# A change to a kernel

A Trainium2 kernel in raw Bass. Each change is traced through the code before it is run; then its result is given, and at the end why.

## The inputs

From the reference program:

~~~python
kernel_name = 'mk_adj_ffn_d1_adj_r2_26b363'
_drawn_inputs = setup_inputs
def setup_inputs(seed: int=0):
    np.random.seed(seed)
    _w = jnp.asarray
    def _rec_inputs():
        import jax
        import jax.numpy as jnp
        _gk = jax.random.key(seed)
        x = -0.0005207 + 1.001 * jax.random.normal(jax.random.fold_in(_gk, 1), (32, 256, 256), jnp.float32)
        _a = jax.random.bernoulli(jax.random.fold_in(_gk, 2), 0.015625, (32, 256, 256))
        adj = _a.astype(jnp.int32)
        return (x, adj)
    x, adj = _rec_inputs()
    def _L0_gnn_setup():
        import jax, jax.numpy as jnp
        import numpy as np
        NEG_INF = -1e+30
        NEG_SLOPE = 0.2
        key = jax.random.key(seed)
        k1, k2, k3, k4, k5 = jax.random.split(key, 5)
        B, N, D, H = (2, 1024, 256, 8)
        k = D // H
        return {'x': jax.random.normal(k1, (B, N, D), dtype=jnp.float32), 'A': jax.random.randint(k2, (B, N, N), 0, 2, dtype=jnp.int32), 'W_proj': jax.random.normal(k3, (D, D), dtype=jnp.float32) * (1.0 / np.sqrt(D)), 'W_att': jax.random.normal(k4, (H, 2 * k), dtype=jnp.float32) * (1.0 / np.sqrt(2 * k)), 'b_att': jax.random.normal(k5, (H,), dtype=jnp.float32) * 0.01}
    _L0_gnn_all = _L0_gnn_setup()
    _L0_gnn_in = {k: v for k, v in _L0_gnn_all.items() if k in ('W_proj', 'W_att', 'b_att')}
    del _L0_gnn_all
    def _L0_ffn_setup():
        import jax, jax.numpy as jnp
        import numpy as np
        B, C, IN_LEN, OUT_LEN, E, TOP_K, N_I = (1, 4096, 256, 256, 8, 2, 16)
        key = jax.random.key(seed)
        ks = jax.random.split(key, 8)
        w = lambda k, shape, sc=0.02: jax.random.normal(k, shape, dtype=jnp.float32) * sc
        return {'x': jax.random.normal(ks[0], (B, C, IN_LEN), dtype=jnp.float32), 'Ins_tk': jax.random.normal(ks[1], (B, N_I, OUT_LEN), dtype=jnp.float32), 'gate_w': w(ks[2], (IN_LEN, E)), 'expert_w': w(ks[3], (E, IN_LEN, OUT_LEN)), 'expert_b': jnp.zeros((E, OUT_LEN), dtype=jnp.float32), 'gamma_w': w(ks[4], (E, OUT_LEN)), 'beta_w': w(ks[5], (E, OUT_LEN, OUT_LEN)), 'rmod_w': w(ks[6], (OUT_LEN, E))}
    _L0_ffn_all = _L0_ffn_setup()
    _L0_ffn_in = {k: v for k, v in _L0_ffn_all.items() if k in ('Ins_tk', 'gate_w', 'expert_w', 'expert_b', 'gamma_w', 'beta_w', 'rmod_w')}
    del _L0_ffn_all
    return {'x': x, 'adj': adj, 'L0_gnn_W_proj': _L0_gnn_in['W_proj'], 'L0_gnn_W_att': _L0_gnn_in['W_att'], 'L0_gnn_b_att': _L0_gnn_in['b_att'], 'L0_ffn_Ins_tk': _L0_ffn_in['Ins_tk'], 'L0_ffn_gate_w': _L0_ffn_in['gate_w'], 'L0_ffn_expert_w': _L0_ffn_in['expert_w'], 'L0_ffn_expert_b': _L0_ffn_in['expert_b'], 'L0_ffn_gamma_w': _L0_ffn_in['gamma_w'], 'L0_ffn_beta_w': _L0_ffn_in['beta_w'], 'L0_ffn_rmod_w': _L0_ffn_in['rmod_w']}
def setup_inputs(seed=0):
    import zlib
    import numpy as np
    out = dict(_drawn_inputs(seed))
    spreads = {'L0_ffn_expert_b': (0.0, 0.8)}
    factors = {'L0_gnn_b_att': 22.269,
     'L0_ffn_Ins_tk': 2.781,
     'L0_ffn_gate_w': 3.451,
     'L0_ffn_expert_w': 8.0,
     'L0_ffn_gamma_w': 8.0,
     'L0_ffn_beta_w': 2.882,
     'L0_ffn_rmod_w': 6.505}
    for name, (base, spread) in spreads.items():
        noise = np.random.default_rng([zlib.crc32(name.encode()), seed]).standard_normal(out[name].shape)
        drawn = base * np.exp(spread * noise) if base else spread * noise
        out[name] = jnp.asarray(drawn.astype(out[name].dtype))
    for name, factor in factors.items():
        out[name] = (out[name] * factor).astype(out[name].dtype)
    return out
~~~

## The kernel

This version passes the check below. Parts that the changes do not touch are left out, as marked.

~~~python
from contextlib import ExitStack
import concourse.bass as bass
from concourse import mybir
F32 = mybir.dt.float32
F32R = mybir.dt.float32r
BF16 = mybir.dt.bfloat16
I32 = mybir.dt.int32
ALU = mybir.AluOpType
ACT = mybir.ActivationFunctionType
AX = mybir.AxisListType
P = 128
EPS = 1e-5
SLOPE = 0.2
MASKED = -1e30
SENTINEL = -3e38
BOUND = 30.0
AR = 2
RING = 8
PARTS = 3
LAG = 5
FILL = 4
def program(nc, x, adj, W_proj, W_att, b_att, ins_tk, gate_w, expert_w, expert_b, gamma_t, beta_w, rmod_w, out):
    G, N, D = x.shape
    H, two_k = W_att.shape
    KH = two_k // 2
    E = gate_w.shape[1]
    NI = ins_tk.shape[1]
    T = N // P
    K = D // P
    HA = 2 * H
    X1 = KH + 1
    assert T == 2 and K == 2 and H * KH == D and D == N and E == 8 and G % 2 == 0
    row_dram = nc.dram_tensor("row_dram", [2, H * N], F32, kind="Internal").ap()
    with ExitStack() as ctx:
        def sb(name, shape, dt=F32):
            return ctx.enter_context(nc.sbuf_tensor(name, shape, dt))
        def bank(name, n=1):
            return ctx.enter_context(nc.psum_tensor(name, [P, 512] if n == 1 else [P, n, 512], F32))
        def sem(name):
            return ctx.enter_context(nc.semaphore(name))
        x_all = sb("x_all", [P, G, T, D])
# ... lines 42 to 46 left out
        ident = sb("ident", [P, P])
# ... lines 48 to 60 left out
        Q = big[:, :, :, :].rearrange("p k e d -> p (k e d)").bitcast(BF16).rearrange("p (b u h i) -> p b u h i", b=2, u=T, h=H)
# ... lines 62 to 70 left out
        insm = sb("insm", [P, K])
        gam_all = sb("gam_all", [P, E])
        gam_col = sb("gam_col", [E, 1])
        rgam = sb("rgam", [P, E])
        expb = sb("expb", [E, D])
        eye = sb("eye", [P, E, E])
        insd = sb("insd", [P, K, E, 3, E])
        gamd = sb("gamd", [E, 3, E])
# ... lines 79 to 83 left out
        V = Vr[0:E, :]
        stats = sb("stats", [P, T, 6])
        mv = sb("mv", [P, T, 2])
        vare = sb("vare", [P, T])
        mhalf = sb("mhalf", [P, T])
        rstd = sb("rstd", [P, T])
# ... lines 90 to 148 left out
        bT, bX, bS = bank("bT"), bank("bX"), bank("bS")
        bR = bank("bR", 2)
        bE = [bank(f"bE{i}") for i in range(3)]
        pT, pA, pB, pC = bT, bX, bS, bR[:, 0]
        pE = [bR[:, 1], *bE]
        names = """id_zero id_one eye16 consts w_in att_in small_in exp_in beta_in watt_prod watt_sum wp_hi wp_lo
            insm_mm insm_sb mod_mm mod_sb diag gate_hi gate_lo exp_scaled exp_hi exp_lo bet_mm v_raw v_hi v_lo v_sel v_sb
            wsq_d wsq_mm bnd_max bnd_ok flag_d x_in adj_in"""
        fast_names = """a_stats a_mv a_var a_rstd a_xn a_xT a_hi a_lo a_xp a_ev a_src a_beta a_mb a_mT a_mneg a_rT a_row
            row_out abc_in b_q b_thr b_t b_rho b_xe b_p0 b_r b_p1 b_p2 b_sum b_S b_Sb
            r_mm r_t0 r_n r_e r_ds r_rd r_o r_z r_x1
            c_stats c_mv c_var c_rstd c_xn c_xT c_hi c_lo c_lT c_lTs c_lb c_lg c_m8 c_vals c_lgm c_rep c_sel c_ex c_sum
            c_rec c_es c_cmb c_ch c_cl c_c3 c_cT c_cTs
            d_mm d_dve d_act d_link d_pool f_fin f_out"""
        slow_names = """stats_d mv_d vare_d rstd_d xn_d xT_mm xTh_d xTl_d xp_mm xh_d asrc_d adst_d mask1 mask2
            bc_mm vmax_d top1 top2 t_d l_d prob_d pT_mm pT_d o_mm rrow_d att_d x1_d
            fstats_d fmv_d fvare_d frstd_d fxn_d fxT_mm fxTh_d fxTl_d lg_mm lg_d m8_d vals_d rep_d sel_d nmx_d ex_d
            rex_d cmb_d cT_mm cT_d v_mm base_d e_mm e_acc out_d"""
        s = {n: sem(n) for n in (names + " " + fast_names).split()}
        s.update(zip(slow_names.split(), (s[n] for n in fast_names.split())))
        assert len(slow_names.split()) <= len(fast_names.split())
        def held(eng, name, value, const=("id_one", 2)):
            if isinstance(value, int):
                eng.wait_ge(s[name], value)
            else:
                register = eng.to_reg(value)
                eng.wait_ge(s[const[0]], const[1])
                eng.wait_ge(s[name], register)
        def fast_path(eng):
            eng.wait_ge(s["flag_d"], 1)
            return eng.value_load(flag[0:1, 0:1], min_val=0, max_val=1)
        def iterations(eng, body, end=G):
            def graphs(it):
                return [it - i if 0 <= it - i < G else None for i in range(LAG + 1)]
            for it in range(LAG + 1):
                body(it % 2, *graphs(it))
            with eng.Fori(LAG + 1, end, 2) as it:
                body(0, *(it - i for i in range(LAG + 1)))
                body(1, *(it + 1 - i for i in range(LAG + 1)))
            for it in range(end, G + LAG):
                body(it % 2, *graphs(it))
        def following(a):
            return None if a is None or (isinstance(a, int) and a + 1 == G) else a + 1
        block = ctx.enter_context(nc.Block())
        @block.sync
        def _(sp):
            def load_x(g, slot):
                sp.dma_start(x_all[:, slot], x[g].rearrange("(p t) d -> p t d", t=T)).then_inc(s["x_in"], 16)
            def load_adj(g, slot):
                sp.dma_start(adj_ring[:, slot], adj[g].rearrange("(p t) n -> p t n", t=T)).then_inc(s["adj_in"], 16)
            sp.dma_start(Wp[:, :, 0:D], W_proj.rearrange("(k p) o -> p k o", p=P)).then_inc(s["w_in"], 16)
            sp.dma_start(Watt[:, :, :, :].rearrange("p h c k -> p (h c k)"),
                         W_att.rearrange("h k -> (h k)").partition_broadcast(P)).then_inc(s["att_in"], 16)
            sp.dma_start(batt[:, :], b_att.partition_broadcast(P)).then_inc(s["att_in"], 16)
            load_x(0, 0)
            load_adj(0, 0)
            load_x(1, 1)
            sp.dma_start(insr[:, :], ins_tk[0]).then_inc(s["small_in"], 16)
            sp.dma_start(gate[:, :, :], gate_w.rearrange("(k p) e -> p k e", p=P)).then_inc(s["small_in"], 16)
            sp.dma_start(rmod[:, :, :], rmod_w.rearrange("(k p) e -> p k e", p=P)).then_inc(s["small_in"], 16)
            sp.dma_start(gammaT[:, :, :], gamma_t.rearrange("(k p) e -> p k e", p=P)).then_inc(s["small_in"], 16)
            sp.dma_start(expb[:, :], expert_b).then_inc(s["small_in"], 16)
            for k in range(K):
                sp.dma_start(big[:, k], expert_w[:, k * P:(k + 1) * P].rearrange("e p d -> p e d")).then_inc(s["exp_in"], 16)
            for k in range(K):
                sp.dma_start(beta_sb[:, k], beta_w[:, k * P:(k + 1) * P].rearrange("e p d -> p e d")).then_inc(s["beta_in"], 16)
            def body(par, a, b, r, c, d, f):
                if a is not None and not (isinstance(a, int) and a + 2 >= G):
                    sp.wait_ge(s["x_in"], (a + 2) * 16)
                    load_x(a + 2, (a + 2) % RING)
                if a is not None and not (isinstance(a, int) and a + 1 == G):
                    sp.wait_ge(s["adj_in"], (a + 1) * 16)
                    if not isinstance(a, int) or a >= 1:
                        sp.wait_ge(s["a_mb"], a)
                    load_adj(a + 1, 1 - par)
                if a is not None:
                    sp.wait_ge(s["a_row"], a + 1)
                    sp.dma_start(row_dram[par].rearrange("(h i) -> h i", h=H), arow[:, :]).then_inc(s["row_out"], 16)
                    sp.wait_ge(s["row_out"], (a + 1) * 16)
                    sp.dma_start(abc[:, par], row_dram[par].partition_broadcast(P)).then_inc(s["abc_in"], 16)
                if f is not None:
                    sp.wait_ge(s["f_fin"], f + 1)
                    sp.dma_start(out[f].rearrange("(p t) d -> p t d", t=T), acc2[:, 1 - par]).then_inc(s["f_out"], 16)
            with sp.If(fast_path(sp) == 1):
                iterations(sp, body, G - 4)
                sp.wait_ge(s["f_out"], G * 16)
            with sp.Else():
                sp.sem_inc(s["out_d"], 16)
                sp.wait_ge(s["bet_mm"], 1)
                for first, last in ((1, AR), (AR, G)):
                    with sp.Fori(first, last) as g:
                        if first == AR:
                            sp.wait_ge(s["x_in"], g * 16)
                            load_x(g, g)
                        sp.wait_ge(s["w_in"], 16)
                        sp.wait_ge(s["adj_in"], g * 16)
                        if first == AR:
                            sp.wait_ge(s["mask1"], (g - AR + 1) * T)
                        load_adj(g, g % AR)
                with sp.Fori(0, G) as g:
                    sp.wait_ge(s["e_acc"], (g + 1) * T * E)
                    sp.dma_start(out[g].rearrange("(p t) d -> p t d", t=T), acc[:, :, :]).then_inc(s["out_d"], 16)
                sp.wait_ge(s["out_d"], (G + 1) * 16)
        @block.gpsimd
        def _(pool):
# ... lines 254 to 264 left out
            pool.affine_select(out=ident[:, :], in_=ident[:, :], compare_op=ALU.not_equal, fill=1.0, base=0,
                               pattern=[[-1, P]], channel_multiplier=1).then_inc(s["id_one"], 1)
            pool.affine_select(out=eye[:, :, :], in_=eye[:, :, :], compare_op=ALU.not_equal, fill=1.0, base=0,
                               pattern=[[1, E], [-1, E]], channel_multiplier=0).then_inc(s["id_one"], 1)
            pool.affine_select(out=rowsel[:, 0:1], in_=rowsel[:, 0:1], compare_op=ALU.is_gt, fill=0.0, base=2 * E,
                               pattern=[[0, 1]], channel_multiplier=-1).then_inc(s["id_one"], 1)
            pool.affine_select(out=rowsel[:, 1:2], in_=rowsel[:, 1:2], compare_op=ALU.is_ge, fill=0.0, base=-2 * E,
                               pattern=[[0, 1]], channel_multiplier=1).then_inc(s["id_one"], 1)
            pool.wait_ge(s["id_one"], 4)
            pool.tensor_copy(ident16[:, :], ident[:, :]).then_inc(s["eye16"], 1)
            def rsqrt(pre, g, m, v, o):
                held(pool, pre + "_mv", (g + 1) * T)
                pool.tensor_scalar(v[:, :], m[:, :, 1], EPS, 1.0, ALU.add, ALU.mult).then_inc(s[pre + "_var"], 1)
                pool.wait_ge(s[pre + "_var"], g + 1)
                pool.tensor_tensor(o[:, :], v[:, :], mhalf[:, :], ALU.pow).then_inc(s[pre + "_rstd"], 1)
            def expert_scaled():
                pool.wait_ge(s["exp_in"], 16 * K)
                pool.wait_ge(s["mod_sb"], 3)
                for half in range(2):
                    es = slice(half * E // 2, (half + 1) * E // 2)
                    pool.tensor_tensor(big[:, :, es, :], big[:, :, es, :],
                                       gam_all[:, es].unsqueeze(1).unsqueeze(3).broadcast_to([P, K, E // 2, D]), ALU.mult).then_inc(s["exp_scaled"], 1)
            def fold(t, g, q):
                y = ybuf[:, 2 * t:2 * t + 2]
                pool.wait_ge(s["d_act"], g * 4 + 3 + t)
                pool.tensor_tensor(y[:, 0], y[:, 0], y[:, 1], ALU.add).then_inc(s["d_pool"], 1)
                pool.wait_ge(s["d_pool"], g * 4 + 2 * t + 1)
                pool.tensor_tensor(yfold[:, q, t, :], y[:, 0, 0, :], y[:, 0, 1, :], ALU.add).then_inc(s["d_pool"], 1)
            def body(par, a, b, r, c, d, f):
                other = 1 - par
                xe_t = xe[:, :, :, :, :].rearrange("p t h c k -> p t (h c k)")
                def weighed():
                    pool.wait_ge(s["a_ev"], (b + 1) * T)
                    pool.wait_ge(s["a_beta"], b + 1)
                    if not (isinstance(b, int) and b == 0):
                        pool.wait_ge(s["b_p2"], b)
                    pool.tensor_tensor(xe[:, :, :, :, :].rearrange("p t h c k -> p (t h) c k"),
                                       xh1[:, other].rearrange("p t h k -> p (t h) k").unsqueeze(2).broadcast_to([P, T * H, 2, X1]),
                                       beta2[:, :, :, :].rearrange("p t h c -> p (t h) c").unsqueeze(3).broadcast_to([P, T * H, 2, X1]),
                                       ALU.mult).then_inc(s["b_xe"], 1)
                def quotient(t):
                    pool.wait_ge(s["r_rd"], r * T + t + 1)
                    pool.tensor_tensor(oo[:, t, :].rearrange("p (h k) -> p h k", h=H), nn[:, t, :, 0:KH],
                                       rden[:, t, :].unsqueeze(2).broadcast_to([P, H, KH]), ALU.mult).then_inc(s["r_o"], 1)
                if b is not None:
                    weighed()
                if c is not None:
                    rsqrt("c", c, mv2, vare2, rstd2)
                if f is not None:
                    fold(1, f, other)
                if r is not None:
                    quotient(0)
                if b is not None:
                    pool.wait_ge(s["b_p0"], b + 1)
                    pool.tensor_tensor(xe_t, xe_t, xp[:, other, :, 0, :], ALU.subtract).then_inc(s["b_r"], 1)
                    if not (isinstance(b, int) and b == 0):
                        pool.wait_ge(s["b_S"], b)
                    pool.tensor_tensor(xsum[:, :, :], xh1[:, other, 0, :, 0:KH], xh1[:, other, 1, :, 0:KH], ALU.add).then_inc(s["b_sum"], 1)
                if b is not None:
                    pool.wait_ge(s["b_p1"], b + 1)
                    pool.tensor_tensor(xp[:, other, :, 2, :], xe_t, xp[:, other, :, 1, :], ALU.subtract).then_inc(s["b_p2"], 1)
                if r is not None:
                    quotient(1)
                if d is not None:
                    fold(0, d, par)
                if following(a) is not None:
                    if a is not None:
                        pool.wait_ge(s["a_xn"], (a + 1) * T)
                    rsqrt("a", following(a), mv, vare, rstd)
            with pool.If(fast_path(pool) == 1):
                rsqrt("a", 0, mv, vare, rstd)
                expert_scaled()
                iterations(pool, body, G - 2)
            with pool.Else():
                expert_scaled()
                with pool.Fori(0, G) as g:
                    mv_done = pool.to_reg((g + 1) * T)
                    pool.wait_ge(s["id_zero"], 2)
                    pool.wait_ge(s["mv_d"], mv_done)
                    pool.tensor_scalar(vare[:, :], mv[:, :, 1], EPS, None, ALU.add).then_inc(s["vare_d"], 1)
                    pool.wait_ge(s["vare_d"], g + 1)
                    pool.tensor_tensor(rstd[:, :], vare[:, :], mhalf[:, :], ALU.pow).then_inc(s["rstd_d"], 1)
                with pool.Fori(0, G) as g:
                    mv_done = pool.to_reg((g + 1) * T)
                    pool.wait_ge(s["id_zero"], 2)
                    pool.wait_ge(s["fmv_d"], mv_done)
                    pool.tensor_scalar(vare[:, :], mv[:, :, 1], EPS, None, ALU.add).then_inc(s["fvare_d"], 1)
                    pool.wait_ge(s["fvare_d"], g + 1)
                    pool.tensor_tensor(rstd[:, :], vare[:, :], mhalf[:, :], ALU.pow).then_inc(s["frstd_d"], 1)
        @block.scalar
        def _(act):
            act.preload_act_table(ACT.Exp)
            def expert_upper():
                for half in range(2):
                    es = slice(half * E // 2, (half + 1) * E // 2)
                    act.wait_ge(s["exp_scaled"], half + 1)
                    for k in range(K):
                        ins = act.activation(Weh[:, k, es, :].rearrange("p e d -> p (e d)"),
                                             big[:, k, es, :].rearrange("p e d -> p (e d)"), ACT.Copy)
                    ins.then_inc(s["exp_hi"], 1)
            def body(par, a, b, r, c, d, f):
                other = 1 - par
                def scaled(k, y):
                    if d is None:
                        return
                    q, t = (k - 1) // T, (k - 1) % T
                    act.wait_ge(s["d_mm"], d * 9 + k + 1)
                    act.wait_ge(s["c_cmb"], d + 1)
                    if not (isinstance(d, int) and d == 0):
                        act.wait_ge(s["d_pool"], (d - 1) * 4 + 2 * (t + 1))
                    for i in range(2):
                        ins = act.activation(ybuf[:, y, i, :], bE[k % 3][:, i * D:(i + 1) * D], ACT.Copy,
                                             scale=cmb2[:, par, t, 2 * q + i:2 * q + i + 1])
                    ins.then_inc(s["d_act"], 1)
                def evacuate(t):
                    act.wait_ge(s["a_xp"], a * T + t + 1)
                    act.activation(xh1[:, par, t, :, 0:KH], bX[:, 0:D].rearrange("p (h k) -> p h k", h=H), ACT.Copy)
                    act.activation(ab[:, par, t, :], bX[:, D:D + HA], ACT.Copy).then_inc(s["a_ev"], 1)
                def part(i, ready):
                    act.wait_ge(s[ready], b + 1)
                    act.activation(xp[:, other, :, i, :], xe[:, :, :, :, :].rearrange("p t h c k -> p t (h c k)"),
                                   ACT.Copy).then_inc(s[f"b_p{i}"], 1)
# ... lines 387 to 473 left out
                        act.wait_ge(s["nmx_d"], g * T + t + 1)
                        act.activation(ex[:, t, :], lg[:, t, 0:E], ACT.Exp, bias=nmx[:, t:t + 1], accum_out=exs[:, t:t + 1]).then_inc(s["ex_d"], 1)
                    act.wait_ge(s["cT_mm"], g + 1)
                    act.activation(cT[:, :, :].rearrange("e t n -> e (t n)"), pB[0:E, 0:N], ACT.Copy).then_inc(s["cT_d"], 1)
        @block.vector
        def _(dve):
            dve.wait_ge(s["w_in"], 16)
            dve.wait_ge(s["att_in"], 32)
            n = 0
            for k in range(K):
                for c in range(2):
                    if n:
                        dve.wait_ge(s["watt_sum"], n)
                    dve.tensor_tensor(wprod[:, :, :], Wp[:, k, 0:D].rearrange("p (h k) -> p h k", h=H), Watt[:, :, c, :],
                                      ALU.mult).then_inc(s["watt_prod"], 1)
                    n += 1
                    dve.wait_ge(s["watt_prod"], n)
                    dve.tensor_reduce(Wp[:, k, D + c * H:D + (c + 1) * H], wprod[:, :, :], AX.X, ALU.add).then_inc(s["watt_sum"], 1)
            dve.wait_ge(s["watt_sum"], n)
            dve.tensor_tensor(wsq[:, :, :], Wp[:, :, D:D + HA], Wp[:, :, D:D + HA], ALU.mult).then_inc(s["wsq_d"], 1)
            dve.tensor_copy(Wph[:, :, :], Wp[:, :, :]).then_inc(s["wp_hi"], 1)
            dve.wait_ge(s["wp_hi"], 1)
# ... lines 496 to 502 left out
            dve.wait_ge(s["bnd_ok"], 2)
            dve.tensor_tensor(flag[:, :], bnd[:, 2:3], bnd[:, 3:4], ALU.mult).then_inc(s["flag_d"], 1)
            dve.wait_ge(s["small_in"], 16 * 5)
            dve.tensor_copy(gateh[:, :, :], gate[:, :, :]).then_inc(s["gate_hi"], 1)
            dve.wait_ge(s["gate_hi"], 1)
            dve.tensor_tensor(gatel[:, :, :], gate[:, :, :], gateh[:, :, :].bitcast(F32), ALU.subtract).then_inc(s["gate_lo"], 1)
            dve.wait_ge(s["insm_mm"], 1)
            dve.tensor_copy(insm[:, :], bS[:, 0:K]).then_inc(s["insm_sb"], 1)
            dve.wait_ge(s["mod_mm"], 1)
            dve.tensor_copy(gam_all[:, :], bS[:, 16:16 + E]).then_inc(s["mod_sb"], 1)
            dve.tensor_copy(rgam[:, :], bS[:, 32:32 + E]).then_inc(s["mod_sb"], 1)
            dve.tensor_copy(gam_col[:, :], bS[0:E, 48:49]).then_inc(s["mod_sb"], 1)
            dve.wait_ge(s["mod_sb"], 3)
            dve.wait_ge(s["id_one"], 4)
            for k in range(K):
                dve.tensor_scalar(insd[:, k], eye[:, :, :].unsqueeze(2).broadcast_to([P, E, 3, E]), insm[:, k:k + 1], None,
                                  ALU.mult).then_inc(s["diag"], 1)
            dve.tensor_scalar(gamd[:, :, :], ident[0:E, 0:E].unsqueeze(1).broadcast_to([E, 3, E]), gam_col[:, 0:1], None,
                              ALU.mult).then_inc(s["diag"], 1)
            def expert_lower(half):
                es = slice(half * E // 2, (half + 1) * E // 2)
                dve.wait_ge(s["exp_hi"], half + 1)
                dve.tensor_tensor(Wel[:, :, es, :], big[:, :, es, :], Weh[:, :, es, :].bitcast(F32), ALU.subtract).then_inc(s["exp_lo"], 1)
            def v_rows():
                dve.wait_ge(s["bet_mm"], 1)
                dve.tensor_copy(Vr[:, :], bE[0][0:3 * E, 0:D]).then_inc(s["v_raw"], 1)
                dve.wait_ge(s["v_raw"], 1)
                dve.tensor_copy(Vh[:, :], Vr[:, :]).then_inc(s["v_hi"], 1)
                dve.wait_ge(s["v_hi"], 1)
                dve.tensor_tensor(Vl[:, :], Vr[:, :], Vh[:, :].bitcast(F32), ALU.subtract).then_inc(s["v_lo"], 1)
                dve.wait_ge(s["v_lo"], 1)
                dve.tensor_scalar(Vl[:, :], Vl[:, :], rowsel[:, 1:2], None, ALU.mult).then_inc(s["v_sel"], 1)
                dve.wait_ge(s["v_sel"], 1)
                dve.scalar_tensor_tensor(V3[:, :], Vh[:, :].bitcast(F32), rowsel[:, 0:1], Vl[:, :], ALU.mult, ALU.add).then_inc(s["v_sb"], 1)
            def moments(t, g, ready, rows, st, pre):
                held(dve, ready, rows)
                dve.bn_stats(st[:, t, :], x_all[:, g % RING, t, :]).then_inc(s[pre + "_stats"], 1)
            def mean_variance(g, st, m, pre):
                held(dve, pre + "_stats", (g + 1) * T)
                for t in range(T):
                    dve.bn_aggr(m[:, t, :], st[:, t, :]).then_inc(s[pre + "_mv"], 1)
            def body(par, a, b, r, c, d, f):
                other = 1 - par
                def targets(pair):
                    if b is None:
                        return
                    dve.wait_ge(s["b_t"], b * 4 + pair + 1)
                    dve.wait_ge(s["b_thr"], b + 1)
                    dve.tensor_tensor(Q[:, other, :, 2 * pair:2 * pair + 2, :], tb[:, :, 2 * pair:2 * pair + 2, :],
                                      thr[:, :, :].unsqueeze(2).broadcast_to([P, T, 2, N]), ALU.is_le).then_inc(s["b_q"], 1)
                def expert(k, half, number, before):
                    if d is None:
                        return
                    q, t = (k - 1) // T, (k - 1) % T
                    if half == 0:
                        dve.wait_ge(s["d_mm"], d * 9 + k + 1)
                        dve.wait_ge(s["d_dve"], d * 5 + before)
                    else:
                        dve.wait_ge(s["d_link"], d * 4 + number - 1)
                    dve.scalar_tensor_tensor(acc2[:, par, t, :], bE[k % 3][:, half * D:(half + 1) * D],
                                             cmb2[:, par, t, 2 * q + half:2 * q + half + 1], acc2[:, par, t, :], ALU.mult,
                                             ALU.add).then_inc(s["d_dve" if half else "d_link"], 1)
                sums = bR[:, :, 0:H * X1].rearrange("p f (h c) -> p f h c", c=2 * X1)
                def scaled_sums(t):
                    if r is None:
                        return
                    dve.wait_ge(s["r_mm"], r * T + t + 1)
                    dve.wait_ge(s["b_rho"], r + 1)
                    dve.tensor_tensor(nt[:, t].rearrange("p (f h) k -> p f h k", f=2), sums[:, :, :, 0:X1],
                                      rho[:, par, t, :].rearrange("p (f h) -> p f h", f=2).unsqueeze(3).broadcast_to([P, 2, H // 2, X1]),
                                      ALU.mult).then_inc(s["r_t0"], 1)
                def row_sums(t):
                    if r is None:
                        return
                    dve.wait_ge(s["r_t0"], r * T + t + 1)
                    dve.tensor_tensor(nn[:, t].rearrange("p (f h) k -> p f h k", f=2), sums[:, :, :, X1:2 * X1],
                                      nt[:, t].rearrange("p (f h) k -> p f h k", f=2), ALU.subtract).then_inc(s["r_n"], 1)
                def empty_rows(t):
                    if r is None:
                        return
                    dve.wait_ge(s["r_n"], r * T + t + 1)
                    dve.tensor_scalar(emp[:, t, :], nn[:, t, 0, KH:X1], 0.0, None, ALU.is_equal).then_inc(s["r_e"], 1)
                def denominators(t):
                    if r is None:
                        return
                    dve.wait_ge(s["r_e"], r * T + t + 1)
                    dve.tensor_scalar(dsum[:, t, :], nn[:, t, :, KH], emp[:, t, :], None, ALU.add).then_inc(s["r_ds"], 1)
                def row_weights(t):
                    if r is None:
                        return
                    dve.wait_ge(s["r_ds"], r * T + t + 1)
                    dve.reciprocal(rden[:, t, :], dsum[:, t, :]).then_inc(s["r_rd"], 1)
                def with_mean(t):
                    if r is None:
                        return
                    dve.wait_ge(s["r_o"], r * T + t + 1)
                    dve.wait_ge(s["b_Sb"], r + 1)
                    dve.scalar_tensor_tensor(oo[:, t, :], sbc[:, par, :], emp[:, t, :], oo[:, t, :], ALU.mult, ALU.add).then_inc(s["r_z"], 1)
                def row_out(t):
                    if r is None:
                        return
                    dve.wait_ge(s["r_z"], r * T + t + 1)
                    dve.scalar_tensor_tensor(x_all[:, r % RING, t, :], oo[:, t, :], 0.0, x_all[:, r % RING, t, :], ALU.max,
                                             ALU.add).then_inc(s["r_x1"], 1)
                def normalise(t, g, to, m, rs, pre):
                    if g is None:
                        return
                    if t == 0:
                        dve.wait_ge(s[pre + "_rstd"], g + 1)
                    dve.tensor_scalar(to[:, t, :], x_all[:, g % RING, t, :], m[:, t, 0:1], rs[:, t:t + 1], ALU.subtract,
                                      ALU.mult).then_inc(s[pre + "_xn"], 1)
                def lower(g, hi, lo, pre):
                    dve.wait_ge(s[pre + "_hi"], g + 1)
                    dve.tensor_tensor(lo.rearrange("p k t n -> p (k t n)"), bT[:, :],
                                      hi.rearrange("p k t n -> p (k t n)").bitcast(F32), ALU.subtract).then_inc(s[pre + "_lo"], 1)
                def neighbour_mask():
                    dve.wait_ge(s["adj_in"], (a + 1) * 16)
                    for t in range(T):
                        ins = dve.tensor_scalar(mb[:, t], adj_ring[:, par, t, :].rearrange("p (q u) -> p u q", u=T), 0, None, ALU.is_gt)
                    ins.then_inc(s["a_mb"], 1)
                def source_terms():
                    dve.wait_ge(s["a_ev"], (a + 1) * T)
                    dve.tensor_tensor(asrc2[:, par], ab[:, par, :, 0:H], batt[:, :].unsqueeze(1).broadcast_to([P, T, H]),
                                      ALU.add).then_inc(s["a_src"], 1)
                def base():
                    dve.wait_ge(s["d_mm"], d * 9 + 1)
                    if not (isinstance(d, int) and d <= 1):
                        dve.wait_ge(s["f_out"], (d - 1) * 16)
                    dve.tensor_tensor(acc2[:, par], bE[0][:, :].rearrange("p (t d) -> p t d", t=T), x_all[:, d % RING],
                                      ALU.add).then_inc(s["d_dve"], 1)
                def router_logits():
                    if c is None:
                        return
                    dve.wait_ge(s["c_lb"], c + 1)
                    dve.tensor_tensor(lg[:, :, 0:E], bS[:, 0:T * E].rearrange("p (t e) -> p t e", t=T),
                                      rgam[:, :].unsqueeze(1).broadcast_to([P, T, E]), ALU.add).then_inc(s["c_lg"], 1)
                def best():
                    if c is None:
                        return
                    held(dve, "c_lg", c + 1)
                    for t in range(T):
                        dve.max(m8[:, t, :], lg[:, t, 0:E]).then_inc(s["c_m8"], 1)
                def shifted():
                    if c is None:
                        return
                    dve.wait_ge(s["c_m8"], (c + 1) * T)
                    dve.tensor_tensor(lgm[:, :, :], lg[:, :, 0:E], m8[:, :, 0:1].broadcast_to([P, T, E]), ALU.subtract).then_inc(s["c_lgm"], 1)
                    dve.tensor_copy(vals[:, :, 0:2], m8[:, :, 0:2]).then_inc(s["c_vals"], 1)
                def without_best():
                    if c is None:
                        return
                    held(dve, "c_vals", c + 1)
                    for t in range(T):
                        dve.match_replace(rep[:, t, 0:14], vals[:, t, :], lg[:, t, 0:14], SENTINEL).then_inc(s["c_rep"], 1)
                def selection():
                    if c is None:
                        return
                    dve.wait_ge(s["c_rep"], (c + 1) * T)
                    dve.tensor_tensor(sel[:, :, :], rep[:, :, 0:E], lg[:, :, 0:E], ALU.not_equal).then_inc(s["c_sel"], 1)
                    dve.wait_ge(s["c_ex"], c + 1)
                    dve.tensor_reduce(exs[:, :], ex[:, :, :], AX.X, ALU.add).then_inc(s["c_sum"], 1)
                    dve.wait_ge(s["c_sel"], c + 1)
                    dve.tensor_tensor(exsel[:, :, :], ex[:, :, :], sel[:, :, :], ALU.mult).then_inc(s["c_es"], 1)
                def over_sum():
                    if c is None:
                        return
                    dve.wait_ge(s["c_sum"], c + 1)
                    dve.reciprocal(rex[:, :], exs[:, :]).then_inc(s["c_rec"], 1)
                def combine():
                    if c is None:
                        return
                    dve.wait_ge(s["c_es"], c + 1)
                    dve.wait_ge(s["c_rec"], c + 1)
                    dve.tensor_tensor(cmb2[:, other], exsel[:, :, :], rex[:, :].unsqueeze(2).broadcast_to([P, T, E]),
                                      ALU.mult).then_inc(s["c_cmb"], 1)
                def weights_upper():
                    if c is None:
                        return
                    dve.wait_ge(s["c_cmb"], c + 1)
                    dve.tensor_copy(c3[:, :, 0, :].bitcast(F32R), cmb2[:, other]).then_inc(s["c_ch"], 1)
                def weights_lower():
                    if c is None:
                        return
                    dve.wait_ge(s["c_ch"], c + 1)
                    dve.tensor_tensor(c3[:, :, 1, :], cmb2[:, other], c3[:, :, 0, :], ALU.subtract).then_inc(s["c_cl"], 1)
                    dve.tensor_copy(c3[:, :, 2, :], c3[:, :, 0, :]).then_inc(s["c_c3"], 1)
                for t in range(T):
                    normalise(t, a, xn, mv, rstd, "a")
                if b is not None:
                    dve.wait_ge(s["a_mneg"], b + 1)
                    if not (isinstance(b, int) and b == 0):
                        dve.wait_ge(s["b_q"], b * 4)
                    dve.tensor_scalar(thr[:, :, :], mtn[:, other], 1.0, SENTINEL, ALU.add, ALU.mult).then_inc(s["b_thr"], 1)
                if c is not None:
                    for t in range(T):
                        moments(t, c, "r_x1", (c + 1) * T, stats2, "c")
                if a is not None:
                    neighbour_mask()
                if c is not None:
                    mean_variance(c, stats2, mv2, "c")
                if d is not None:
                    base()
                if a is not None:
                    lower(a, xTh[:, :, :, :], xTl[:, :, :, :], "a")
                scaled_sums(0)
# ... lines 708 to 714 left out
                if f is not None:
                    dve.wait_ge(s["d_pool"], (f + 1) * 4)
                    dve.wait_ge(s["d_dve"], (f + 1) * 5)
                    dve.tensor_tensor(acc2[:, other], acc2[:, other], yfold[:, other], ALU.add).then_inc(s["f_fin"], 1)
                if c is not None:
                    lower(c, fTh[:, other], fTl[:, other], "c")
# ... lines 721 to 759 left out
                if isinstance(a, int) and a == 0:
                    expert_lower(0)
                    expert_lower(1)
                if isinstance(a, int) and a == FILL - 1:
                    v_rows()
            with dve.If(fast_path(dve) == 1):
                for t in range(T):
                    moments(t, 0, "x_in", 16, stats, "a")
                mean_variance(0, stats, mv, "a")
                iterations(dve, body, G - 2)
            with dve.Else():
                expert_lower(0)
                expert_lower(1)
                v_rows()
                with dve.Fori(0, G) as g:
                    dve.wait_ge(s["x_in"], (g + 1) * 16)
                    for t in range(T):
                        dve.bn_stats(stats[:, t, :], x_all[:, g, t, :]).then_inc(s["stats_d"], 1)
                    for t in range(T):
                        stats_done = dve.to_reg(g * T + t + 1)
                        dve.wait_ge(s["id_one"], 2)
                        dve.wait_ge(s["stats_d"], stats_done)
                        dve.bn_aggr(mv[:, t, :], stats[:, t, :]).then_inc(s["mv_d"], 1)
                    dve.wait_ge(s["rstd_d"], g + 1)
                    for t in range(T):
                        dve.tensor_scalar(xn[:, t, :], x_all[:, g, t, :], mv[:, t, 0:1], rstd[:, t:t + 1], ALU.subtract,
                                          ALU.mult).then_inc(s["xn_d"], 1)
                    dve.wait_ge(s["xTh_d"], g + 1)
                    dve.tensor_tensor(xTl[:, :, :, :].rearrange("p k t n -> p (k t n)"), pT[:, :],
# ... lines 789 to 824 left out
                with dve.Fori(0, G) as g:
# ... lines 826 to 867 left out
                    for n in range(T * E):
# ... lines 869 to 873 left out
                        dve.scalar_tensor_tensor(acc[:, t, :], pE[b % 4][:, (n % 2) * D:(n % 2 + 1) * D], cmb[:, t, e:e + 1],
                                                 acc[:, t, :], ALU.mult, ALU.add).then_inc(s["e_acc"], 1)
        @block.tensor
        def _(pe):
            pe.wait_ge(s["consts"], 7)
            pe.wait_ge(s["id_one"], 4)
            pe.wait_ge(s["eye16"], 1)
            pe.wait_ge(s["wsq_d"], 1)
# ... lines 882 to 891 left out
            for k in range(K):
                pe.matmul(bS[:, 32:32 + E], insm[:, k:k + 1].broadcast_to([P, P]), rmod[:, k, :], start=k == 0, stop=k == K - 1)
            for k in range(K):
                mm = pe.matmul(bS[0:E, 48:49], gammaT[:, k, :], insm[:, k:k + 1], start=k == 0, stop=k == K - 1)
            mm.then_inc(s["mod_mm"], 1)
            pe.wait_ge(s["wp_lo"], 1)
            pe.wait_ge(s["mod_sb"], 3)
            pe.wait_ge(s["flag_d"], 1)
            def v_rows(piece):
                if piece == 0:
                    pe.wait_ge(s["beta_in"], 16 * K)
                    pe.wait_ge(s["diag"], K + 1)
                for e in range(piece * E // FILL, (piece + 1) * E // FILL):
                    for k in range(K):
                        pe.matmul(bE[0][0:3 * E, 0:D], insd[:, k, e].rearrange("p a b -> p (a b)"), beta_sb[:, k, e, :],
                                  start=e + k == 0, stop=False)
                if piece == FILL - 1:
                    pe.matmul(bE[0][0:3 * E, 0:D], gamd[:, :, :].rearrange("p a b -> p (a b)"), expb[:, :], start=False,
                              stop=True).then_inc(s["bet_mm"], 1)
            def body(par, a, b, r, c, d, f):
                other = 1 - par
                def three(out, hi, lo, whi, wlo, first=True, last=True):
                    for k in range(K):
                        for i, (p, w) in enumerate(((hi, whi), (hi, wlo), (lo, whi))):
                            mm = pe.matmul(out, p(k), w(k), start=k == 0 and i == 0, stop=k == K - 1 and i == 2)
                    return mm
# ... lines 918 to 963 left out
                def projection(t):
                    three(bX[:, 0:D + HA], lambda k: xTh[:, k, t, :], lambda k: xTl[:, k, t, :],
                          lambda k: Wph[:, k, :], lambda k: Wpl[:, k, :]).then_inc(s["a_xp"], 1)
                def turn(to, g, rows, ready, done):
                    pe.wait_ge(s[ready], (g + 1) * T)
                    for k in range(K):
                        for t in range(T):
                            mm = pe.transpose(to[:, (k * T + t) * P:(k * T + t + 1) * P], rows[:, t, k * P:(k + 1) * P], ident[:, :])
                    mm.then_inc(s[done], 1)
                def mask_turned():
                    pe.wait_ge(s["a_mb"], a + 1)
                    pe.wait_ge(s["a_row"], a + 1)
                    for u in range(T):
                        for t in range(T):
                            mm = pe.transpose(bS[:, 0:N].bitcast(BF16)[:, (u * T + t) * P:(u * T + t + 1) * P], mb[:, t, u, :], ident16[:, :])
                    mm.then_inc(s["a_mT"], 1)
                def logits():
                    if not (isinstance(c, int) and c == 0):
                        pe.wait_ge(s["c_cTs"], c)
                    else:
                        pe.wait_ge(s["a_mneg"], a)
                    if isinstance(c, int) and c == 0:
                        pe.wait_ge(s["gate_lo"], 1)
                    pe.wait_ge(s["c_lo"], c + 1)
                    three(bS[0:E, 0:N], lambda k: gateh[:, k, :], lambda k: gatel[:, k, :],
                          lambda k: fTh[:, other, k].rearrange("p t n -> p (t n)"),
                          lambda k: fTl[:, other, k].rearrange("p t n -> p (t n)")).then_inc(s["c_lT"], 1)
                def source_rows():
                    pe.wait_ge(s["a_src"], a + 1)
                    if c is not None:
                        held(pe, "c_lg", c + 1)
                    elif a:
                        pe.wait_ge(s["a_mneg"], a)
                    for t in range(T):
                        mm = pe.transpose(bS[0:H, t * P:(t + 1) * P], asrc2[:, par, t, :], ident[:, :])
                    mm.then_inc(s["a_rT"], 1)
                def node_mean():
                    if a is not None:
                        pe.wait_ge(s["a_ev"], (a + 1) * T)
                    pe.wait_ge(s["b_sum"], b + 1)
                    pe.matmul(bX[:, 0:D].rearrange("p (h k) -> p h k", h=H), mean_w[:, :], xsum[:, :, :],
                              start=True, stop=True).then_inc(s["b_S"], 1)
# ... lines 1006 to 1051 left out
                chunk(8)
                if isinstance(a, int) and a < FILL:
                    v_rows(a)
            with pe.If(fast_path(pe) == 1):
                iterations(pe, body)
            with pe.Else():
                for piece in range(FILL):
                    v_rows(piece)
                pe.wait_ge(s["v_sb"], 1)
                with pe.Fori(0, G) as g:
                    pe.wait_ge(s["xn_d"], (g + 1) * T)
                    for k in range(K):
                        for t in range(T):
# ... lines 1065 to 1121 left out
_INS = ["x", "adj", "L0_gnn_W_proj", "L0_gnn_W_att", "L0_gnn_b_att", "L0_ffn_Ins_tk", "L0_ffn_gate_w",
        "L0_ffn_expert_w", "L0_ffn_expert_b", "L0_ffn_gamma_w", "L0_ffn_beta_w", "L0_ffn_rmod_w"]
def kernel(**inputs):
# ... lines 1125 to 1129 left out
    for name in _INS:
# ... lines 1131 to 1133 left out
        args.append(nc.dram_tensor(f"in_{name}", a.shape, mybir.dt.from_np(a.dtype), kind="ExternalInput").ap())
    out = nc.dram_tensor("out", arrays["in_x"].shape, F32, kind="ExternalOutput").ap()
# ... lines 1136 to 1139 left out
~~~

## The check

Each version is built for the chip and then run in the instruction-level simulator with its race detector on. The run must end, and the outputs must be finite and agree with the reference within bounds. A version can fail by a data race, a semaphore race, a deadlock, NaN or inf, wrong values, a read of memory that it has not written, or a refusal by the build. The simulator fills memory that was never written with NaN and refuses most reads of bytes that still belong to an earlier tile. The race detector takes semaphore waits and drains, with what follows from them, as order. Queue order serves between TensorE's matmuls and transposes, except in the row-tile case below; on another engine it does not order a compute instruction's write after an earlier compute instruction's read, whatever the distance. It also counts as data races, when nothing orders them, two engines on one PSUM bank and 32-partition quadrant, reads included; two matmuls from different row tiles of one tiling mode into one bank and quadrant; and two Pool instructions in which different Q7 cores both read or both write the same 16 partitions, the cores being counted from each operand's start partition. A wait on an engine's compute instruction covers its earlier compute instructions. Most reads of SBUF or PSUM bytes last written under another tensor's name are refused, padding included.

## Change 1, to the kernel above

~~~diff
--- before.py
+++ after.py
@@ -18,7 +18,7 @@
 RING = 8
 PARTS = 3
 LAG = 5
-FILL = 4
+FILL = 3
 def program(nc, x, adj, W_proj, W_att, b_att, ins_tk, gate_w, expert_w, expert_b, gamma_t, beta_w, rmod_w, out):
     G, N, D = x.shape
     H, two_k = W_att.shape
@@ -154,12 +154,13 @@
         names = """id_zero id_one eye16 consts w_in att_in small_in exp_in beta_in watt_prod watt_sum wp_hi wp_lo
             insm_mm insm_sb mod_mm mod_sb diag gate_hi gate_lo exp_scaled exp_hi exp_lo bet_mm v_raw v_hi v_lo v_sel v_sb
             wsq_d wsq_mm bnd_max bnd_ok flag_d x_in adj_in"""
-        fast_names = """a_stats a_mv a_var a_rstd a_xn a_xT a_hi a_lo a_xp a_ev a_src a_beta a_mb a_mT a_mneg a_rT a_row
+        fast_names = """a_xn a_xT a_hi a_lo a_xp a_ev a_src a_beta a_mb a_mT a_mneg a_rT a_row
             row_out abc_in b_q b_thr b_t b_rho b_xe b_p0 b_r b_p1 b_p2 b_sum b_S b_Sb
             r_mm r_t0 r_n r_e r_ds r_rd r_o r_z r_x1
             c_stats c_mv c_var c_rstd c_xn c_xT c_hi c_lo c_lT c_lTs c_lb c_lg c_m8 c_vals c_lgm c_rep c_sel c_ex c_sum
             c_rec c_es c_cmb c_ch c_cl c_c3 c_cT c_cTs
-            d_mm d_dve d_act d_link d_pool f_fin f_out"""
+            d_mm d_dve d_act d_link d_pool f_fin f_out
+            a_stats a_mv a_var a_rstd"""
         slow_names = """stats_d mv_d vare_d rstd_d xn_d xT_mm xTh_d xTl_d xp_mm xh_d asrc_d adst_d mask1 mask2
             bc_mm vmax_d top1 top2 t_d l_d prob_d pT_mm pT_d o_mm rrow_d att_d x1_d
             fstats_d fmv_d fvare_d frstd_d fxn_d fxT_mm fxTh_d fxTl_d lg_mm lg_d m8_d vals_d rep_d sel_d nmx_d ex_d
@@ -196,11 +197,11 @@
                 sp.dma_start(x_all[:, slot], x[g].rearrange("(p t) d -> p t d", t=T)).then_inc(s["x_in"], 16)
             def load_adj(g, slot):
                 sp.dma_start(adj_ring[:, slot], adj[g].rearrange("(p t) n -> p t n", t=T)).then_inc(s["adj_in"], 16)
+            load_x(0, 0)
             sp.dma_start(Wp[:, :, 0:D], W_proj.rearrange("(k p) o -> p k o", p=P)).then_inc(s["w_in"], 16)
             sp.dma_start(Watt[:, :, :, :].rearrange("p h c k -> p (h c k)"),
                          W_att.rearrange("h k -> (h k)").partition_broadcast(P)).then_inc(s["att_in"], 16)
             sp.dma_start(batt[:, :], b_att.partition_broadcast(P)).then_inc(s["att_in"], 16)
-            load_x(0, 0)
             load_adj(0, 0)
             load_x(1, 1)
             sp.dma_start(insr[:, :], ins_tk[0]).then_inc(s["small_in"], 16)
@@ -277,6 +278,7 @@
                 pool.tensor_scalar(v[:, :], m[:, :, 1], EPS, 1.0, ALU.add, ALU.mult).then_inc(s[pre + "_var"], 1)
                 pool.wait_ge(s[pre + "_var"], g + 1)
                 pool.tensor_tensor(o[:, :], v[:, :], mhalf[:, :], ALU.pow).then_inc(s[pre + "_rstd"], 1)
+            rsqrt("a", 0, mv, vare, rstd)
             def expert_scaled():
                 pool.wait_ge(s["exp_in"], 16 * K)
                 pool.wait_ge(s["mod_sb"], 3)
@@ -332,7 +334,6 @@
                         pool.wait_ge(s["a_xn"], (a + 1) * T)
                     rsqrt("a", following(a), mv, vare, rstd)
             with pool.If(fast_path(pool) == 1):
-                rsqrt("a", 0, mv, vare, rstd)
                 expert_scaled()
                 iterations(pool, body, G - 2)
             with pool.Else():
@@ -477,6 +478,16 @@
                     act.activation(cT[:, :, :].rearrange("e t n -> e (t n)"), pB[0:E, 0:N], ACT.Copy).then_inc(s["cT_d"], 1)
         @block.vector
         def _(dve):
+            def moments(t, g, ready, rows, st, pre):
+                held(dve, ready, rows)
+                dve.bn_stats(st[:, t, :], x_all[:, g % RING, t, :]).then_inc(s[pre + "_stats"], 1)
+            def mean_variance(g, st, m, pre):
+                held(dve, pre + "_stats", (g + 1) * T)
+                for t in range(T):
+                    dve.bn_aggr(m[:, t, :], st[:, t, :]).then_inc(s[pre + "_mv"], 1)
+            for t in range(T):
+                moments(t, 0, "x_in", 16, stats, "a")
+            mean_variance(0, stats, mv, "a")
             dve.wait_ge(s["w_in"], 16)
             dve.wait_ge(s["att_in"], 32)
             n = 0
@@ -508,17 +519,18 @@
             dve.tensor_tensor(gatel[:, :, :], gate[:, :, :], gateh[:, :, :].bitcast(F32), ALU.subtract).then_inc(s["gate_lo"], 1)
             dve.wait_ge(s["insm_mm"], 1)
             dve.tensor_copy(insm[:, :], bS[:, 0:K]).then_inc(s["insm_sb"], 1)
-            dve.wait_ge(s["mod_mm"], 1)
-            dve.tensor_copy(gam_all[:, :], bS[:, 16:16 + E]).then_inc(s["mod_sb"], 1)
-            dve.tensor_copy(rgam[:, :], bS[:, 32:32 + E]).then_inc(s["mod_sb"], 1)
-            dve.tensor_copy(gam_col[:, :], bS[0:E, 48:49]).then_inc(s["mod_sb"], 1)
-            dve.wait_ge(s["mod_sb"], 3)
-            dve.wait_ge(s["id_one"], 4)
-            for k in range(K):
-                dve.tensor_scalar(insd[:, k], eye[:, :, :].unsqueeze(2).broadcast_to([P, E, 3, E]), insm[:, k:k + 1], None,
+            def modulation():
+                dve.wait_ge(s["mod_mm"], 1)
+                dve.tensor_copy(gam_all[:, :], bS[:, 16:16 + E]).then_inc(s["mod_sb"], 1)
+                dve.tensor_copy(rgam[:, :], bS[:, 32:32 + E]).then_inc(s["mod_sb"], 1)
+                dve.tensor_copy(gam_col[:, :], bS[0:E, 48:49]).then_inc(s["mod_sb"], 1)
+                dve.wait_ge(s["mod_sb"], 3)
+                dve.wait_ge(s["id_one"], 4)
+                for k in range(K):
+                    dve.tensor_scalar(insd[:, k], eye[:, :, :].unsqueeze(2).broadcast_to([P, E, 3, E]), insm[:, k:k + 1], None,
+                                      ALU.mult).then_inc(s["diag"], 1)
+                dve.tensor_scalar(gamd[:, :, :], ident[0:E, 0:E].unsqueeze(1).broadcast_to([E, 3, E]), gam_col[:, 0:1], None,
                                   ALU.mult).then_inc(s["diag"], 1)
-            dve.tensor_scalar(gamd[:, :, :], ident[0:E, 0:E].unsqueeze(1).broadcast_to([E, 3, E]), gam_col[:, 0:1], None,
-                              ALU.mult).then_inc(s["diag"], 1)
             def expert_lower(half):
                 es = slice(half * E // 2, (half + 1) * E // 2)
                 dve.wait_ge(s["exp_hi"], half + 1)
@@ -534,13 +546,6 @@
                 dve.tensor_scalar(Vl[:, :], Vl[:, :], rowsel[:, 1:2], None, ALU.mult).then_inc(s["v_sel"], 1)
                 dve.wait_ge(s["v_sel"], 1)
                 dve.scalar_tensor_tensor(V3[:, :], Vh[:, :].bitcast(F32), rowsel[:, 0:1], Vl[:, :], ALU.mult, ALU.add).then_inc(s["v_sb"], 1)
-            def moments(t, g, ready, rows, st, pre):
-                held(dve, ready, rows)
-                dve.bn_stats(st[:, t, :], x_all[:, g % RING, t, :]).then_inc(s[pre + "_stats"], 1)
-            def mean_variance(g, st, m, pre):
-                held(dve, pre + "_stats", (g + 1) * T)
-                for t in range(T):
-                    dve.bn_aggr(m[:, t, :], st[:, t, :]).then_inc(s[pre + "_mv"], 1)
             def body(par, a, b, r, c, d, f):
                 other = 1 - par
                 def targets(pair):
@@ -698,6 +703,8 @@
                         moments(t, c, "r_x1", (c + 1) * T, stats2, "c")
                 if a is not None:
                     neighbour_mask()
+                if isinstance(a, int) and a == 0:
+                    modulation()
                 if c is not None:
                     mean_variance(c, stats2, mv2, "c")
                 if d is not None:
@@ -763,11 +770,9 @@
                 if isinstance(a, int) and a == FILL - 1:
                     v_rows()
             with dve.If(fast_path(dve) == 1):
-                for t in range(T):
-                    moments(t, 0, "x_in", 16, stats, "a")
-                mean_variance(0, stats, mv, "a")
                 iterations(dve, body, G - 2)
             with dve.Else():
+                modulation()
                 expert_lower(0)
                 expert_lower(1)
                 v_rows()
@@ -895,7 +900,6 @@
                 mm = pe.matmul(bS[0:E, 48:49], gammaT[:, k, :], insm[:, k:k + 1], start=k == 0, stop=k == K - 1)
             mm.then_inc(s["mod_mm"], 1)
             pe.wait_ge(s["wp_lo"], 1)
-            pe.wait_ge(s["mod_sb"], 3)
             pe.wait_ge(s["flag_d"], 1)
             def v_rows(piece):
                 if piece == 0:
@@ -989,6 +993,8 @@
                           lambda k: fTh[:, other, k].rearrange("p t n -> p (t n)"),
                           lambda k: fTl[:, other, k].rearrange("p t n -> p (t n)")).then_inc(s["c_lT"], 1)
                 def source_rows():
+                    if isinstance(a, int) and a == 0:
+                        pe.wait_ge(s["mod_sb"], 3)
                     pe.wait_ge(s["a_src"], a + 1)
                     if c is not None:
                         held(pe, "c_lg", c + 1)
@@ -1055,6 +1061,7 @@
             with pe.If(fast_path(pe) == 1):
                 iterations(pe, body)
             with pe.Else():
+                pe.wait_ge(s["mod_sb"], 3)
                 for piece in range(FILL):
                     v_rows(piece)
                 pe.wait_ge(s["v_sb"], 1)
~~~

### Trace

1. The diff in order.
 - `FILL` goes 4 → 3: three `v_rows` pieces into `bE[0]`.
 - `a_stats a_mv a_var a_rstd` move to the end of `fast_names`, so the slow aliases shift.
 - SP issues `load_x(0, 0)` first.
 - Pool runs `rsqrt("a", 0, ...)` before the branch.
 - DVE runs `moments`/`mean_variance` for graph 0 first.
 - The gamma copies out of `bS` and the `insd`/`gamd` writes become `modulation()`, called in the body at a == 0 and in the slow branch.
 - PE's `mod_sb` wait moves into `source_rows` at a == 0, and into the slow branch.

2. FILL = 3, E = 8. The ranges `piece * E // FILL` give e = 0..1, 2..4 and 5..7, so all eight experts are covered once. `start=e + k == 0` holds only in piece 0, and the closing `gamd` matmul with `stop=True` comes at piece 2. PE calls `v_rows(a)` for a = 0, 1, 2. DVE calls its `v_rows()` at a == 2 and waits for `bet_mm` 1. Both lie inside the six static iterations.

3. Does another user of `bE[0]` collide with pieces that now end in trip 2? The expert work belongs to d = it - 4, first at trip 4. Accumulation and the read of `bE[0]` now sit one trip earlier, further from it. PE's wait ahead of its first d matmul lies in left-out `chunk` lines. DVE's `v_rows` follows all its other trip-2 work, so PE's trip 2 can get what it needs from DVE before piece 2. No cycle is printed there.

4. Semaphore aliases. The slow names number 14 + 13 + 16 + 9 = 52. The fast names are now 13 + 14 + 9 = 36 up to `r_x1`, and the 52nd is `c_rep`, sixteenth of the c group. The four moved names stand at the very end, beyond 52. Increments of `a_stats`, `a_mv`, `a_var` and `a_rstd` made before the branch therefore never disturb a slow counter. Had they stayed first, `stats_d` would have started at 2. The length assertion holds, since only the order changed.

5. DVE's first instructions. `moments(t, 0, "x_in", 16, ...)` waits for `x_in` 16 and reads `x_all[:, 0]`. `mean_variance` waits for `a_stats` 2 and makes two increments of `a_mv`. Can the `x_in` wait be met by the wrong DMA? SP issues `load_x(1, 1)` onto the same semaphore without a wait. The Trainium skill's DMA page warns that partial completions of two such transfers can mix. The earlier version had this same pair of loads and this same threshold, and no other edge from load 1 to DVE is printed. The logical relation is unchanged; what changes is that DVE now waits while load 0 is young, and that W, Watt and batt transfers, besides the adj one, stand between loads 0 and 1. A checker that judges by logical order sees the same case. Some risk stays with one that judges by timing.

6. Pool's early `rsqrt`. It waits for `a_mv` 2, writes `vare`, waits for `a_var` 1, then reads `vare` and `mhalf`. Is `mhalf` written by then? Its writer is not printed. Pool has just passed `pool.wait_ge(s["id_one"], 4)`, met by its own affine_selects, and that covers earlier Pool instructions, any memset of `mhalf` among those opening lines included. The full-partition operands also keep each Q7 core on its own partitions.

7. Can this early Pool stall hold up something needed by DVE? `id_one` and `eye16` are issued before it. DVE needs only `x_in` for `a_mv`, and SP issues that load first, with no wait. There is no cycle. `expert_scaled()` follows and waits for `mod_sb` 3.

8. Trip 0 on DVE: `normalise` waits for `a_rstd` 1, which Pool gives before `expert_scaled`. `neighbour_mask` waits for `adj_in` 16, a load issued without a wait. `modulation` waits for `mod_mm` 1. PE issues that before its body; among its printed requirements are `consts`, `id_one`, `eye16` and `wsq_d`, and `insm_sb` is produced by DVE before the branch. So `mod_sb` reaches 3, Pool scales the experts, ACT gets `exp_scaled`, and `expert_lower` at the end of DVE's trip 0 gets `exp_hi`. Had `rsqrt` 0 stood behind the expert scaling, a loop would have closed; it stands in front.

9. Bank `bS`. DVE reads columns 16..23, 32..39 and 48 in `modulation`, now while PE may be in its body. Which PE writes to `bS` can come in trip 0? `turn` for a is paired with `lower`, which reads `bT`; `projection` goes to `bX`. `logits` needs c, first at trip 3. `mask_turned` writes `bS` but waits for `a_row` 1, which follows the transposed rows. `source_rows` is the first printed writer, and it now waits for `mod_sb` 3: three DVE increments, each on a copy, so all reads have completed. The PSUM page forbids even disjoint columns of one bank and quadrant at the same time; this wait closes that too. Some `crossings` lines are left out.

10. ACT on `bS` in trip 0: its reads there take the transposed rows or masks, made after `source_rows`, hence after `mod_sb` 3. `bX` evacuation and `bT` are other banks. The banks behind `wsq_mm` are settled by the retained PE wait for `flag_d`.

11. Consumers of the delayed results. `gam_all` is read by Pool after `mod_sb` 3. `insd` and `gamd` are read by PE after `diag` 3, that is K + 1. `rgam` is read by DVE at c, after the DVE wait for `mod_sb` 3. `gam_col` is read after the same wait. `insm` was copied before the branch, and its PE consumer precedes `mod_mm`. Nothing printed reads them sooner.

12. Later trips. At a = 0 Pool computes rstd for graph 1 after `a_xn` 2, so the single-buffered `rstd` is free. Counts continue from `a_mv` 2 and `a_rstd` 1, as when graph 0 was handled inside the branch. The final trip has `following(a)` None and is untouched.

13. Slow branch. DVE rewrites `stats` and `mv` after the early work. `expert_lower` first waits for `exp_hi`, which follows `exp_scaled`, which follows Pool's early `rsqrt`, so the old reads are covered. PE waits for `mod_sb` 3 before `v_rows`, and DVE calls `modulation()` first. Consistent.

14. Weighing: the riskiest new overlap is DVE reading `bS` during PE's body, closed by the `mod_sb` wait in `source_rows`. The shared `x_in` semaphore and hidden ordering lines leave some doubt. No printed line leads to a failure, so the forecast is a pass.

Verdict before the run: it passes the check (chance of passing: 83 in 100).

### Result

The version failed with a semaphore race.

~~~text
SemaphoreRace: DVE (I-1632) waits for semaphore $134 x_in >= 16, which can be met by SP (I-52) (incremented it to 16) and also by SP (I-57) (incremented it to 32): on hardware the wait may pass after either.
~~~

## Trying a fix

The message says that DVE's wait for `x_in >= 16` can pass after SP's I-52, which brings the count to 16, or after I-57, which brings it to 32. These are `load_x(0, 0)` and `load_x(1, 1)`, issued with no wait between them, so nothing orders their completions. Step 5 raised this pair but took it as unchanged. The change set it off by moving `moments(t, 0, "x_in", 16, stats, "a")` to DVE's start, while the loads are in flight; the former late place likely hid it. One cure is to order load 1's increment after load 0's or after the wait. An SP wait for 16 before `load_x(1, 1)` supplies the former, like the body's `(a + 2) * 16` wait, and leaves DVE's early start alone. `adj_in` is already chained so; the other printed preamble waits on shared DMA counts take the full total.

~~~diff
--- before.py
+++ after.py
@@ -204,4 +204,5 @@
             sp.dma_start(batt[:, :], b_att.partition_broadcast(P)).then_inc(s["att_in"], 16)
             load_adj(0, 0)
+            sp.wait_ge(s["x_in"], 16)
             load_x(1, 1)
             sp.dma_start(insr[:, :], ins_tk[0]).then_inc(s["small_in"], 16)
~~~

Load 1 is now issued only after all 16 increments of load 0, so its own can no longer stand in for them. Counts and thresholds stay as they were, and load 2 already waits for 32. No cycle arises, because load 0 is issued first and waits for nothing. The remaining risk is a second fault that this one hid, such as a `bS` access or an order in left-out lines after `modulation` moved; the printed waits cover those seen. Chance of passing: 86 in 100.

The patched version passed the check.

The run confirms that the named race is gone and that no second fault shows; the patched version was not run on a chip. It cures the fault and keeps all of the change. It gives up the overlap of load 0 with load 1 and, as SP issues in order, with every load below it. The wait and `load_x(1, 1)` could stand lower.

## Why change 1 failed

The deciding rule is that of a wait for at least a count: an increment that it does not count is safe when it is ordered after the wait, or after the increments that the wait counted. Load 1 was ordered after neither.

The passing kernel had the same two loads. There DVE waited for `small_in` 16 * 5 before `moments`, and SP issues those five DMAs after `load_x(1, 1)`. On an SDMA engine a semaphore increment lands only after that engine's earlier writes, so at the full count both x loads had likely finished. The change moved `moments` above that wait.

A chip can be harmed (not run). The Trainium skill's page "DMA: Bandwidth & Descriptors" states that with two DMAs in flight on one semaphore, increments from the later one can fill the count. `bn_stats` could then read part of `x_all[:, 0]` stale.

The trace in hindsight. Step 5 asked the right question and cited the right warning, then dismissed it with "no other edge from load 1 to DVE is printed". That overlooks a printed wait. The old DVE stream ran `dve.wait_ge(s["small_in"], 16 * 5)` before the branch that held `moments(t, 0, "x_in", 16, stats, "a")`. The change hoists `moments` above it, and above `w_in` and `att_in` too, leaving no DVE wait in front.

"The logical relation is unchanged" was therefore assumed from equal loads and an equal threshold, not checked against what preceded the wait. Listing the DVE waits before each position of `moments`, with SP's issue order beside them, would have shown the loss. "A checker that judges by logical order sees the same case" is false for the same reason.

Step 14 then filed the place under doubt and ranked the `bS` overlap as the riskiest. Its "No printed line leads to a failure" is false, since the two loads and the hoisted wait are all printed. The alias count in step 4 (52 slow names, the last on `c_rep`) holds on recount.

To carry over. When a wait on a DMA semaphore is hoisted to an earlier place, list the waits it passes. If one of them had covered a later DMA on the same semaphore, that DMA can now be in flight and meet the threshold in place of the intended one, unless it is ordered after the hoisted wait or after the increments that the wait counts.
